# A change to a kernel

A Trainium2 kernel in raw Bass. Each change is traced through the code before it is run; then its result is given, and at the end why.

## The inputs

The reference program's inputs, by name, type and shape:

~~~text
L0_attn_x: float32 [4, 1024, 512]
L0_attn_norm1_w: float32 [512]
L0_attn_wq: float32 [512, 256]
L0_attn_wk: float32 [512, 256]
L0_attn_wv: float32 [512, 512]
L0_attn_w_ig: float32 [512, 8]
L0_attn_b_ig: float32 [8]
L0_attn_w_fg: float32 [512, 8]
L0_attn_b_fg: float32 [8]
L0_attn_w_og: float32 [512, 512]
L0_attn_mh_w: float32 [512]
L0_attn_w_out: float32 [512, 512]
L0_attn_norm2_w: float32 [512]
L0_attn_w_gate: float32 [512, 2048]
L0_attn_w_up: float32 [512, 2048]
L0_attn_w_down: float32 [2048, 512]
L0_ffn_lut: float32 [16]
L0_ffn_gate_idx: int32 [1376, 512]
L0_ffn_up_idx: int32 [1376, 512]
L0_ffn_down_idx: int32 [512, 1376]
~~~

## The kernel

This version passes the check below. Parts that the changes do not touch are left out, as marked.

~~~python
import concourse.bass as bass
from concourse import mybir
from contextlib import ExitStack
import numpy as np
P = 128
D = 512
KT = D // P
H = 8
DQ = 32
DV = 64
VS = DV + 1
G = 2
HG = H // G
BATCH, SEQ = 4, 1024
TOK = 512
NB = TOK // P
HALVES = SEQ // TOK
FF, INTER, LUT = 2048, 1376, 16
NF = -(-INTER // P)
NFP = 12
NM = FF // P
# ... lines 22 to 79 left out
    def __init__(self, sem, per_pass, names, credit=0, ahead=0):
        self.sem, self.per_pass, self.names, self.credit, self.ahead = sem, per_pass, names, credit, ahead
# ... lines 82 to 84 left out
        b, half = at
# ... lines 86 to 93 left out
    def __init__(self, sem, per_pass, names, early, credit=0):
# ... lines 95 to 103 left out
class Tiles:
    def __init__(self, sems, per_pass, done):
        self.gate = Steps(sems["pe_gate"], per_pass, ["done"], credit=done)
        self.up = Steps(sems["pe_up"], per_pass, ["done"], credit=2 + done)
        self.down = Steps(sems["pe_down"], per_pass, ["done"], credit=2 + done)
        self.tanh = Steps(sems["act_tanh"], per_pass, ["done"], credit=done)
        self.hid = Steps(sems["act_hid"], per_pass, ["hi"], credit=done)
        self.gated = Steps(sems["vec_gate"], per_pass, ["done"], credit=1 + done)
        self.hm = Steps(sems["vec_hm"], per_pass, ["done"], credit=1 + done)
        self.low = Steps(sems["pool_hid"], per_pass, ["lo"], credit=1 + done)
def program(nc, x, w_attn, w_gates, norm1, b_gates, mh_w, norm2, w_mlp, lut, idx, out):
# ... lines 115 to 117 left out
    with ctx:
        def sb(name, shape, dt=f32):
            return ctx.enter_context(nc.sbuf_tensor(name, shape, dt))
        def sem(name):
            return ctx.enter_context(nc.semaphore(name))
# ... lines 123 to 130 left out
        WQ = [sb(f"qk_w_{s}", [P, KT, D], f32r) for s in ("hi", "lo")]
        with nc.sbuf_tensor("look_w", [P, 16, D], f32) as look_w:
# ... lines 133 to 135 left out
        WVO = [sb(f"vo_w_{s}", [P, 2, KT, D], f32r) for s in ("hi", "lo")]
        WO = [sb(f"out_w_{s}", [P, KT, D], f32r) for s in ("hi", "lo")]
# ... lines 138 to 142 left out
        with nc.sbuf_tensor("first_rows", [P, 12, D], f32) as first_rows:
            pass
        W3 = sb("gud", [P, 2, 3, 2, D], f32r)
        XN = [sb(f"xn_{i}", [P, NB, D]) for i in range(2)]
        XH = [[sb(f"act{i}_{s}", [P, KT, TOK], f32r) for s in ("hi", "lo")] for i in range(2)]
        th = sb("th", [P, TOK])
        hm = sb("hm", [P, TOK])
# ... lines 150 to 155 stand in the diff
        va = sb("va", [P, NB * H * VS + P - VS])
        qbd = sb("qbd", [P, HG, P])
        ar = sb("ar", [P, HG, P])
# ... lines 159 to 173 left out
        tf = sb("tf", [P, NB, H])
        ef = sb("ef", [P, NB, H])
        st6 = sb("st6", [P, NB, 6])
# ... lines 177 to 182 stand in the diff
        rh = sb("rh", [P, H])
        ident = sb("ident", [P, P])
        maskd = sb("maskd", [P, P])
# ... lines 186 to 195 left out
        def og(half):
            return XN[1 - half]
        def rows(at):
            o = first_rows[:, 8:12, :] if here(at, SECOND) else XN[1 - at[1]]
# ... lines 200 to 214 left out
        to = [th, hm]
        ix = raw_gu[:, 0, :].rearrange("p (a n) -> p a n", a=2).bitcast(i32)
        yz = raw_gu[:, 1, :].rearrange("p (a n) -> p a n", a=2)
        xn_first = first_rows[:, 0:NB, :]
        ar2, ex2, ct2, qbd2 = [first_rows[:, NB + i, :].rearrange("p (h n) -> p h n", h=HG) for i in range(4)]
        rest = [look_w[:, i * NB:(i + 1) * NB, :] for i in range(4)]
# ... lines 221 to 226 left out
        ACC = [ctx.enter_context(nc.psum_tensor(f"acc{i}", [P, D], f32)) for i in range(NB)]
# ... lines 228 to 235 left out
        ld_dn = [sem(f"ld_dn{i}") for i in range(2)]
# ... lines 237 to 270 left out
        vec_w = sem("vec_w")
# ... lines 272 to 290 left out
        act_qkT = Steps(sem("act_qkT"), NB, ["part", "done"])
        act_v = Steps(sem("act_v"), NB, ["done"])
        act_o = Steps(sem("act_o"), NB, ["done"])
# ... lines 294 to 299 stand in the diff
        vec_o = Steps(sem("vec_o"), NB, ["done"])
        vec_qkT = Steps(sem("vec_qkT"), NB, ["lo"], credit=-NB)
        vec_unit = Steps(sem("vec_unit"), UNITS, ["weights", "before", "heads", "update", "state"])
        vec_norm = Steps(sem("vec_norm"), NB, ["size", "floor", "inverse", "divided", "squares", "sums", "mean", "scaled", "gated"])
        vec_hoT = Steps(sem("vec_hoT"), NB, ["lo"])
        vec_x1 = Steps(sem("vec_x1"), NB, ["x1", "stats", "mv", "ms", "ms2"])
# ... lines 306 to 316 stand in the diff
        pool_norm = Steps(sem("pool_norm"), NB, ["root"])
        pool_x1 = Steps(sem("pool_x1"), NB, ["root"])
        pool_ln = Steps(sem("pool_ln"), 1, ["root", "root1"], ahead=1)
        vec_rest = Steps(sem("vec_rest"), 2 * NB, ["done"], credit=1 - BATCH * HALVES * 2 * NB)
# ... lines 321 to 331 left out
        GHO = Tiles(tile_sems, NF, BATCH * HALVES * (NM - NF))
        POOL_CONSTS = 9
        IDENT_DONE = 3
        FIRST, SECOND, TAIL = (0, 0), (0, 1), (BATCH, 0)
        def here(at, place):
            return isinstance(at[0], int) and at == place
        def previous(at):
            return at[0], at[1] - 1
# ... lines 340 to 375 left out
        def raw_part(m):
            return raw_mlp[:, (0, 2, 1, 3)[m % 4], 0:3 * D].rearrange("p (g n) -> p g n", g=3)
        def pick(at, u, even, odd):
            return odd if here(at, FIRST) and u % 2 else even
        def xt_bank(at, i):
            return ACC[2 + i % 2] if here(at, FIRST) else (B, A, GB, UB)[i]
        def ho_bank(at, i):
            return B if not here(at, FIRST) else UB if i < NB - 1 else GB
        def pj_bank(at, n):
            return ACC[2 + n % 2] if here(at, SECOND) and n < 2 * NB else AB[n % 2]
        def chunk_stored(e, at, i):
            e.wait_ge(st_qk[i], at[0] * (HALVES * 32) + (at[1] * 32 + 32))
# ... lines 388 to 392 left out
        def stack_loaded(at, u):
            return at[0] * (HALVES * NB * 96) + ((at[1] - 1) * NB + u // 2 + 1) * 96
        def max_loaded(at, j):
            return at[0] * (HALVES * NB * 8) + (at[1] * NB // 2 + j // 2 + 1) * 16
        def raw_w(kind, k):
            return XN[1][:, k, :] if kind == 1 else raw_gu[:, k // 2, (k % 2) * D:(k % 2 + 1) * D]
        def w_part(s, kind):
            return WQ[s] if kind == 0 else WVO[s][:, kind - 1, :, :] if kind < 3 else WO[s]
        def loads(of, at, t):
            b, half = at
            if of is MLP:
                return b * (NM * 16) + ((half * NM + t) // 2 + 1) * 16
            done = BATCH * HALVES * (NM - NF) // 2
            return b * (NF * 16) + (done + (half * NF + t) // 2 + 1) * 16
        def slot(of, at, t):
            return (at[1] * (NM if of is MLP else NF) + t) % 2
        PRE = (0, -1)
        def tiles_left(e, steps, at):
            if not here(at, FIRST):
                e.wait_ge(steps.sem, steps.before(previous(at)))
        def wait(e, steps, at, k, name="done"):
            e.wait_ge(steps.sem, steps.of(at, k, name))
        block = ctx.enter_context(nc.Block())
        @block.sync
        def _(sp):
            sp.sem_inc(ld_x[0], 16)
            sp.sem_inc(st_w, 16)
            for i in range(NB):
                sp.sem_inc(st_qk[i], 32)
            for z in range(2):
                sp.sem_inc(st_out[z], 16)
                sp.sem_inc(ld_gu[z], 16 * NM // 2)
                sp.sem_inc(ld_dn[z], 16 * NM // 2)
            for i in (2, 3):
                sp.dma_start(XN[0][:, i, :], x[i * P:(i + 1) * P, :]).then_inc(ld_first[i], 16)
# ... lines 428 to 602 left out
            sp.dma_start(ghost_parts[NF - 1, pad:P, 4 * D:6 * D], va[pad:P, 0:2 * D]).then_inc(st_pad, 16)
            sp.wait_ge(ld_vo[0], 32 + 32 * HALVES * (BATCH - 1))
            sp.wait_ge(ld_vo[1], 32 * HALVES * (BATCH - 1))
            sp.wait_ge(st_xt, 32 * (BATCH * HALVES - 1))
            sp.wait_ge(st_x1, 16 * BATCH * HALVES)
            blocks = [(BATCH + n // HALVES, n % HALVES) for n in range(BATCH * HALVES)]
            for n, at in enumerate(blocks):
                half = at[1]
                for t in range(NF):
# ... lines 612 to 618 left out
                    if t in (1, 2) and n + 1 < len(blocks):
                        if t == 1 and n:
                            wait(sp, GHO.up, blocks[n - 1], NF - 1)
# ... lines 622 to 624 left out
                    if t == 3:
                        if n:
                            wait(sp, vec_out, blocks[n - 1], NB - 1)
                            sp.dma_start(rows_of(out, (n - 1) * TOK), rest[1 - half]).then_inc(st_out[1 - half], 16)
                        else:
                            wait(sp, vec_out, (BATCH, -1), NB - 1)
                            sp.dma_start(rows_of(mlp_rows, (BATCH * HALVES - 1) * TOK), XN[0][:]).then_inc(st_mlp[0], 16)
                    if t == 4:
                        sp.wait_ge(st_out[half], 16 * (n // 2 + 1))
                        sp.dma_start(rest[half], rows_of(x, n * TOK)).then_inc(ld_rest[0], 16)
                    if t == 5:
                        sp.wait_ge(vec_rest.sem, vec_rest.before(at))
                        sp.dma_start(rest[2], rows_of(x1_rows, n * TOK)).then_inc(ld_rest[1], 16)
                    if t == 6:
# ... lines 639 to 641 left out
                        sp.dma_start(rest[3], rows_of(mlp_rows, n * TOK)).then_inc(ld_rest[2], 16)
            last = blocks[-1]
            for i in range(NB):
                first = (BATCH * HALVES - 1) * TOK + i * P
                wait(sp, vec_out, last, i)
                sp.dma_start(out[first:first + P, :], rest[last[1]][:, i, :]).then_inc(st_out[last[1]], 16)
# ... lines 648 to 650 left out
        def _(pe):
            pe.sem_inc(pe_unit.sem, 1)
            pe.sem_inc(MLP.up.sem, 2)
            pe.sem_inc(MLP.down.sem, 2)
# ... lines 655 to 663 left out
            def toks(i):
                return slice(i * P, (i + 1) * P)
            def proj(at, n, begin=0, end=3 * KT):
                kind, i = n // NB, n % NB
                if begin:
# ... lines 669 to 675 stand in the diff
                    pass
                elif n < 2:
                    wait(pe, vec_xT, previous(at), NB - 2 + n, "lo")
                elif n < NB + 2:
                    wait(pe, act_qk, at, n - 2, "k")
                elif n < 2 * NB + 2:
                    wait(pe, act_v, at, n - 2 - NB)
                else:
# ... lines 684 to 689 stand in the diff
                    mm.then_inc((pe_qk, pe_v, pe_o)[kind].sem, 1)
            def transposes(dst, srcs, stage):
                for k, s in enumerate(srcs):
                    mm = pe.transpose(dst[:, k * P:(k + 1) * P], s, ident[:])
                mm.then_inc(stage.sem, 1)
            def q_k_T(at, i):
                wait(pe, act_qk, at, i, "k")
                if i:
                    wait(pe, act_qkT, at, i - 1, "done")
                    if not here(at, FIRST):
                        wait(pe, vec_qkT, at, i - 1, "lo")
# ... lines 701 to 704 left out
            def unit_1(at, u):
# ... lines 706 to 719 left out
                if u % 2 and u >= 3:
                    wait(pe, vec_hoT, at, u // 2 - 1, "lo")
# ... lines 722 to 743 left out
            def ho_T(at, i):
# ... lines 745 to 749 left out
                elif i < NB - 1:
                    wait(pe, vec_hoT, at, i - 1, "lo")
                else:
                    wait(pe, act_qkT, SECOND, NB - 1, "done")
                    wait(pe, vec_qkT, SECOND, NB - 1, "lo")
                f = hn[:, :, :].rearrange("p h d -> p (h d)")
                transposes(ho_bank(at, i), [f[:, k * P:(k + 1) * P] for k in range(KT)], pe_hoT)
            def out_proj(at, i):
                wait(pe, vec_hoT, at, NB - 1, "lo")
# ... lines 759 to 767 left out
                split((ACC[i] if here(at, FIRST) else AB[i % 2])[:], [pair(XH[at[1]], S_, k, toks(i)) for k in range(KT)],
                      [pair(WO, S_, k, S_) for k in range(KT)]).then_inc(pe_out.sem, 1)
            def h2_T(at, i):
# ... lines 771 to 774 left out
                    wait(pe, vec_x1, at, i + 2, "x1")
                else:
                    wait(pe, vec_h2S, at, i - 2, "scaled")
# ... lines 778 to 784 stand in the diff
                    if i >= 2:
                        wait(pe, vec_xT, at, i - 2, "lo")
                elif i < 2:
                    wait(pe, vec_h2S, at, i + 2, "scaled")
                else:
                    wait(pe, MLP.gated if i == 2 else MLP.hm, previous(at), NM - 1)
                transposes(xt_bank(at, i), [src[:, i, k * P:(k + 1) * P] for k in range(KT)], pe_xT)
            def gate(of, at, t, act, stage=None):
                z = slot(of, at, t)
                if of is MLP and here(at, FIRST):
                    pe.wait_ge(mlp_lo[0], t + 1)
                else:
                    pe.wait_ge(ld_gu[z], loads(of, at, t))
                if t == 0 and stage:
                    wait(pe, act_qkT, stage, NB - 1, "done")
                    wait(pe, vec_qkT, stage, NB - 1, "lo")
                else:
                    wait(pe, of.gated, at, t - 1)
                if t == 0:
                    if of is MLP:
                        wait(pe, vec_h2T, at, NB - 1, "lo")
                        if not stage:
                            wait(pe, vec_xT, at, NB - 1, "lo")
                    elif here(at, TAIL):
                        wait(pe, vec_xT, previous(at), NB - 1, "lo")
                    else:
                        n = (at[0] - BATCH) * HALVES + at[1]
                        pe.wait_ge(ld_xt[n % 2], 32 * ((n + 1) // 2))
                    pe.sem_inc(pe_passed, 1)
                split(GB[:], [(W3[:, z, 0, 0, toks(k)], W3[:, z, 0, 1, toks(k)]) for k in range(KT)],
                      [pair(act, S_, k, S_) for k in range(KT)]).then_inc(of.gate.sem, 1)
            def up(of, at, t, act, stage=None):
                z = slot(of, at, t)
                if t == 0 and stage:
                    wait(pe, vec_rows, stage, 0, "factors")
                else:
# ... lines 821 to 826 stand in the diff
                    pe.wait_ge(vec_out.sem, vec_out.before(at))
                    if here(at, FIRST):
                        wait(pe, vec_h2S, at, NB - 1, "scaled")
                if of is MLP and here(at, FIRST):
                    pe.wait_ge(mlp_lo[1], t + 1)
                else:
                    pe.wait_ge(ld_dn[z], loads(of, at, t))
                wait(pe, of.hid, at, t, "hi")
                for i in range(NB):
                    for n in range(2):
                        pe.matmul(ACC[i][:], HH[0][:, toks(i)], W3[:, z, 2, n, :], start=t == 0 and n == 0, stop=False)
                wait(pe, of.low, at, t, "lo")
                for i in range(NB):
                    mm = pe.matmul(ACC[i][:], HH[1][:, toks(i)], W3[:, z, 2, 0, :], start=False, stop=t == last)
                mm.then_inc(of.down.sem, 1)
# ... lines 842 to 853 stand in the diff
                wait(pe, act_gates, at, 0, "logits")
                pe.sem_inc(pe_passed, 1)
                for i in range(NB):
                    mm = pe.transpose(UB[:, i * 4 * H:(i + 1) * 4 * H], gts(at)[:, toks(i)], ident[0:4 * H, 0:4 * H])
                mm.then_inc(pe_gates.sem, 1)
            def gate_rows(at):
                wait(pe, act_gates, at, 0, "log")
                if here(at, SECOND):
                    wait(pe, vec_hoT, FIRST, NB - 2, "lo")
                pe.sem_inc(pe_passed, 1)
                for i in range(NB):
                    mm = pe.transpose(UB[0:40, toks(i)], gt[:, i, :], ident[:])
                mm.then_inc(pe_gates.sem, 1)
            def factors(at):
                wait(pe, act_gates, at, 0, "exps")
                wait(pe, vec_rows, at, 0, "a")
                pe.sem_inc(pe_passed, 1)
# ... lines 871 to 978 left out
            for b in range(1, BATCH):
                for half in range(HALVES):
# ... lines 981 to 984 left out
            for n in range(BATCH * HALVES):
                at = (BATCH + n // HALVES, n % HALVES)
                for t in range(NF):
                    gate(GHO, at, t, XH[at[1]])
                    up(GHO, at, t, XH[at[1]])
# ... lines 990 to 996 stand in the diff
                wait(act, pe_xT, at, i)
                if not here(at, PRE) and not here(at, FIRST):
                    wait(act, MLP.up, previous(at), NM - 1)
                act.activation(XH[1 - at[1] % 2][0][:, :, i * P:(i + 1) * P], xt_bank(at, i)[:].rearrange("p (k n) -> p k n", k=KT),
                               ACT.Copy).then_inc(act_xT.sem, 1)
            def tanh(of, at, t, stage=None):
# ... lines 1003 to 1005 left out
                act.wait_ge(of.hm.sem, of.hm.of(at, t, "done") - 1)
                act.activation(th[:], GB[:], ACT.Tanh, scale=0.5).then_inc(of.tanh.sem, 1)
            def hid(of, at, t):
# ... lines 1009 to 1014 stand in the diff
                act.wait_ge(ld_const, 16 * 4)
                act.wait_ge(ld_wg, 16)
                for k in range(KT):
                    act.activation(WG[:, k, 0, :], raw_dn[:, k * 2 * H:(k + 1) * 2 * H], ACT.Copy, scale=n1[:, k:k + 1])\
                        .then_inc(act_w, 1)
            def weights_hi(kind):
                for k in range(KT):
                    if kind == 1:
                        act.wait_ge(ld_wv[k // 2], 16)
                    else:
                        act.wait_ge(ld_wr[k // 2], (16, 0, 32, 48)[kind])
                    if kind < 3:
                        act.activation(w_part(0, kind)[:, k, :], raw_w(kind, k), ACT.Copy, scale=n1[:, k:k + 1]).then_inc(act_w, 1)
                    else:
                        act.activation(w_part(0, kind)[:, k, :], raw_w(kind, k), ACT.Copy).then_inc(act_w, 1)
            def mlp_hi_(m, part):
                z = m % 2
                act.wait_ge(ld_mlp[m % 4], 16 * (m // 4 + 1))
                if m >= 2:
                    act.wait_ge((st_gu, st_dn)[part][z], 16 * (m // 2))
                    wait(act, (MLP.up, MLP.down)[part], FIRST, m - 2)
                kinds = slice(2, 3) if part else slice(0, 2)
                act.activation(W3[:, z, kinds, 0, :], raw_part(m)[:, kinds, :], ACT.Copy).then_inc(mlp_hi[part], 1)
# ... lines 1038 to 1047 left out
            def look_step(at, n, what):
# ... lines 1049 to 1070 left out
                else:
# ... lines 1072 to 1075 left out
                    ins = act.activation(level_of(n, what), bit0(), ACT.Identity, bias=lt[:, 2 * what:2 * what + 1],
                                         scale=ld[:, what:what + 1])
                ins.then_inc(look_act, 1)
                if what == "z" and n + 1 < (LEFT if here(at, TAIL) else PER_PAIR):
                    if n:
                        act.wait_ge(look_act, in_act(at, n - 1, "m3"))
                        act.wait_ge(look_b0, count(at, PER_PAIR, n))
                        act.sem_inc(act_passed, 1)
                    load_idx(at, n + 1)
            def upper(at, n):
                act.wait_ge(look_vec, in_vec(at, n, STEPS_V))
                if n > span_of(look_kind(at))[0]:
                    pair_stored(act, at, n - 1)
                act.activation(pair[:, 0, :].bitcast(f32r), level_of(n, 2), ACT.Copy).then_inc(ghost_hi, 1)
# ... lines 1090 to 1098 stand in the diff
                wait(act, pe_gates, at, 0, "logits")
                if here(at, SECOND):
                    wait(act, vec_o, FIRST, NB - 1)
                act.activation(gts(at)[:, :], UB[0:4 * H, :], ACT.Copy).then_inc(act_gates.sem, 1)
            def gate_logs(at):
                wait(act, vec_rows, at, 0, "biased")
                act.activation(gt[:, :, 0:H], gn2[:, :, 0:H], ACT.Tanh, scale=1 / CAP).then_inc(act_gates.sem, 1)
                act.activation(tf[:, :, :], gn2[:, :, H:], ACT.Tanh, scale=1 / CAP).then_inc(act_gates.sem, 1)
                wait(act, act_gates, at, 0, "tanh_f")
                act.activation(ef[:, :, :], tf[:, :, :], ACT.Exp, scale=-CAP).then_inc(act_gates.sem, 1)
                wait(act, act_gates, at, 0, "exp")
                act.activation(gt[:, :, 32:40], ef[:, :, :], ACT.Ln, bias=1.0).then_inc(act_gates.sem, 1)
            def gate_rows(at):
                wait(act, pe_gates, at, 0, "rows")
                if here(at, FIRST):
                    act.wait_ge(vec_w, 3 * KT)
# ... lines 1115 to 1118 left out
                act.activation(rows(at)[1], UB[32:40, :], ACT.Copy).then_inc(act_gates.sem, 1)
            def exps(at):
# ... lines 1121 to 1123 left out
                act.activation(rwe[96:96 + H, :], rows(at)[2], ACT.Copy).then_inc(act_gates.sem, 1)
# ... lines 1125 to 1128 left out
            def load_max(at, j):
                if j == 0:
                    act.wait_ge(st_max, at[0] * (HALVES * 16) + (at[1] * 16 + 16))
# ... lines 1132 to 1135 left out
            def qk(at, i):
# ... lines 1137 to 1143 left out
                act.activation(qn(at, i), bank[:, 0:H * DQ], ACT.Copy, scale=R1[:, 1, i:i + 1]).then_inc(act_qk.sem, 1)
                act.activation(kn_(at)[:, i, :], bank[:, H * DQ:], ACT.Copy, scale=R1[:, 0, i:i + 1]).then_inc(act_qk.sem, 1)
            def qkT_(at, i):
                wait(act, pe_qkT, at, i)
                both = GB[:, :].rearrange("p (z g n) -> p z g n", z=2, g=G)
                if here(at, FIRST):
                    for z in range(2):
                        act.activation(qkT_first[:, z, :, i * P:(i + 1) * P], both[:, z], ACT.Copy).then_inc(act_qkT.sem, 1)
# ... lines 1152 to 1154 left out
                act.activation(part_rows(at, i)[0], GB[:], ACT.Copy).then_inc(act_qkT.sem, 1)
                act.activation(qT[:, :, i * P:(i + 1) * P], both[:, 0], ACT.Copy).then_inc(act_qkT.sem, 1)
            def store_qk(at, i):
                if here(at, FIRST):
                    return
                wait(act, vec_qkT, at, i, "lo")
# ... lines 1161 to 1163 left out
            def v(at, i):
# ... lines 1165 to 1167 left out
                act.activation(va_(at)[:, i * H * VS:(i + 1) * H * VS].rearrange("p (h d) -> p h d", h=H)[:, :, 0:DV],
                               pj_bank(at, NB + i)[:].rearrange("p (h d) -> p h d", h=H), ACT.Copy,
                               scale=r1[at[1]][:, 0, i:i + 1]).then_inc(act_v.sem, 1)
# ... lines 1171 to 1215 left out
            def qbd_(at, u):
# ... lines 1217 to 1220 left out
                for h in range(HG):
                    act.activation(pick(at, u, qbd, qbd2)[:, h, :], qkT_first[:, 0, g, j * P:(j + 1) * P], ACT.Copy,
                                   scale=bdm[:, h:h + 1]).then_inc(act_qbd.sem, 1)
            def unit(at, u):
# ... lines 1225 to 1233 left out
                for h in range(HG):
                    ins = act.activation(pick(at, u, ex, ex2)[:, h, :], mq[:, j % 2, g * HG + h, :], ACT.Exp,
                                         bias=rn[:, c + h:c + h + 1], scale=-1.0)
# ... lines 1237 to 1241 left out
            def units_first():
# ... lines 1243 to 1283 left out
                for i in range(NB):
# ... lines 1285 to 1287 left out
                    act.activation(XH[0][0][:, :, i * P:(i + 1) * P], ct[:, :, :] if i % 2 else qbd[:, :, :],
                                   ACT.Copy).then_inc(act_h2T.sem, 1)
# ... lines 1290 to 1294 left out
            def tiles(at):
                mb = previous(at)
                stage = None if here(at, TAIL) else at
                def h2_T(i):
                    wait(act, vec_h2S, at, i, "scaled")
                    wait(act, pe_out, at, i)
                    act.activation(XH[at[1]][0][:, :, i * P:(i + 1) * P], ct[:, :, :] if i % 2 else qbd[:, :, :],
                                   ACT.Copy).then_inc(act_h2T.sem, 1)
                for t in range(NM):
# ... lines 1304 to 1319 left out
                    if looks(at) and not stage:
                        if t == 0:
                            act.wait_ge(ld_vo[0], 32 + 32 * HALVES * (BATCH - 1))
                            act.wait_ge(ld_vo[1], 32 * HALVES * (BATCH - 1))
# ... lines 1324 to 1332 left out
                if stage:
                    for i in range(NB):
                        x_T(at, i)
                hid(MLP, mb, NM - 1)
# ... lines 1337 to 1339 left out
            for b in range(1, BATCH):
                for half in range(HALVES):
# ... lines 1342 to 1346 left out
            tiles(TAIL)
            for n in range(BATCH * HALVES):
# ... lines 1349 to 1355 stand in the diff
                dve.sem_inc(steps.sem, 1)
            def ln_stats(at, xs, par, loads):
                if not here(at, PRE):
                    dve.wait_ge(ld_x[par], loads)
                for i in range(NB):
                    if here(at, PRE):
                        dve.wait_ge(ld_first[i], 16)
                    dve.bn_stats(st6[:, i, :], xs[:, i, :]).then_inc(vec_ln.sem, 1)
                wait(dve, vec_ln, at, 0, f"stats{NB - 1}")
                dve.sem_inc(vec_passed, 1)
                for i in range(NB):
                    dve.bn_aggr(mv[:, i, :], st6[:, i, :]).then_inc(vec_ln.sem, 1)
# ... lines 1368 to 1383 stand in the diff
            def gates_lo():
                for k in range(KT):
                    dve.wait_ge(act_w, k + 1)
                    dve.scalar_tensor_tensor(WG[:, k, 1, :], raw_dn[:, k * 2 * H:(k + 1) * 2 * H], n1[:, k:k + 1],
                                             WG[:, k, 0, :].bitcast(f32), ALU.mult, ALU.subtract).then_inc(vec_w, 1)
            def weights_lo(kind, ks=range(KT)):
                for k in ks:
                    dve.wait_ge(act_w, (kind + 1) * KT + k + 1)
                    dve.scalar_tensor_tensor(w_part(1, kind)[:, k, :], raw_w(kind, k), n1[:, k:k + 1],
# ... lines 1393 to 1412 stand in the diff
            def const(ins):
                nonlocal n
                n += 1
                ins.then_inc(vec_const, 1)
            const(dve.tensor_reduce(bdm[:], ident[:].rearrange("p (h d) -> p h d", h=HG), AX.X, ALU.add))
            const(dve.tensor_copy(rep[:, :, :], ident[0:H, 0:H].unsqueeze(2).to_broadcast([H, H, DQ])))
            const(dve.tensor_scalar(mhb[:], mhb[:], 0.5, None, ALU.mult))
            const(dve.tensor_tensor(ld[:], lt[:, 1::2], lt[:, 0::2], ALU.subtract))
            weights_lo(1)
# ... lines 1422 to 1435 left out
            def choose(at, n, q):
# ... lines 1437 to 1441 left out
                dve.sem_inc(vec_passed, 1)
                dve.copy_predicated(level_of(n, lower), mask_of(n, k).bitcast(i32), level_of(n, upper)).then_inc(look_vec, 1)
            def gated(of, at, t):
                wait(dve, of.tanh, at, t)
                dve.scalar_tensor_tensor(th[:], th[:], 1.0, GB[:], ALU.add, ALU.mult).then_inc(of.gated.sem, 1)
            def product(of, at, t):
                wait(dve, of.up, at, t)
                wait(dve, of.gated, at, t)
                dve.wait_ge(of.low.sem, of.low.of(at, t, "lo") - 1)
                dve.scalar_tensor_tensor(hm[:], th[:], 0.5, UB[:], ALU.mult, ALU.mult).then_inc(of.hm.sem, 1)
            def x1_(at, i):
# ... lines 1453 to 1458 left out
                wait(dve, vec_x1, at, i, "stats")
                dve.sem_inc(vec_passed, 1)
                dve.bn_aggr(mv[:, i, :], st6[:, i, :]).then_inc(vec_x1.sem, 1)
                wait(dve, vec_x1, at, i, "mv")
                dve.scalar_tensor_tensor(ve[:, i:i + 1], mv[:, i, 0:1], mv[:, i, 0:1], mv[:, i, 1:2],
                                         ALU.mult, ALU.add).then_inc(vec_x1.sem, 1)
                wait(dve, vec_x1, at, i, "ms")
                dve.tensor_scalar(ve[:, i:i + 1], ve[:, i:i + 1], EPS_RMS, None, ALU.add).then_inc(vec_x1.sem, 1)
            def h2_(at, i):
                wait(dve, pool_x1, at, i, "root")
                if i == 3 and not here(at, FIRST):
                    wait(dve, pe_h2T, at, 0)
                dve.tensor_scalar((h2_rows0 if here(at, FIRST) else h2_rows)[i], XN[at[1]][:, i, :], rs[:, i:i + 1], None,
                                  ALU.mult).then_inc(vec_h2.sem, 1)
            def h2_scale(at, i):
                wait(dve, pe_h2T, at, i)
                if i >= 2:
                    wait(dve, act_h2T, at, i - 2, "hi")
                    wait(dve, vec_h2T, at, i - 2, "lo")
                dst = ct if i % 2 else qbd
                src = ACC[i] if here(at, FIRST) else AB[i % 2]
                dve.tensor_tensor(dst[:, :, :], src[:].rearrange("p (k n) -> p k n", k=KT),
                                  n2[:].unsqueeze(2).to_broadcast([P, KT, P]), ALU.mult).then_inc(vec_h2S.sem, 1)
# ... lines 1482 to 1525 left out
            def gate_factors(at):
# ... lines 1527 to 1534 left out
                row(at, "bound", dve.tensor_tensor(rw[64:64 + H, :], g_, mx[:, 1:], ALU.subtract))
# ... lines 1536 to 1539 left out
            def open_gate(at, i):
# ... lines 1541 to 1546 left out
                dve.scalar_tensor_tensor(og(at[1])[:, i, :], to[i % 2][:], 1.0, mhb[:], ALU.add, ALU.mult)\
                    .then_inc(vec_o.sem, 1)
            def qkT_lo(at, i):
                wait(dve, act_qkT, at, i, "done")
                high, low = part_rows(at, i)
                dve.tensor_tensor(low, GB[:], high.bitcast(f32), ALU.subtract).then_inc(vec_qkT.sem, 1)
# ... lines 1553 to 1560 stand in the diff
                    qkT_lo(at, 1)
                    dve.wait_ge(st_mlp[1 - at[1]], at[0] * 16)
                gate_sum(at)
# ... lines 1564 to 1569 left out
                if here(at, FIRST):
                    x_T(FIRST, 0)
                    x_T(FIRST, 1)
                row_factors(at)
                if here(at, FIRST):
                    x_T(FIRST, 2)
                    x_T(FIRST, 3)
# ... lines 1577 to 1584 left out
            def weights(at, u):
# ... lines 1586 to 1590 left out
                dve.tensor_tensor(pick(at, u, ct, ct2)[:, :, :],
                                  pick(at, u, B, ACC[1])[:].rearrange("p (h n) -> p h n", h=HG),
                                  pick(at, u, ex, ex2)[:, :, :], ALU.mult).then_inc(vec_unit.sem, 1)
            def unit_2(at, u):
# ... lines 1595 to 1598 left out
                dve.tensor_tensor(tt[:, :, :], pick(at, u, B, ACC[1])[:, 0:HG * VS].rearrange("p (h n) -> p h n", h=HG),
                                  factor(j, 0, g * HG, HG, VS), ALU.mult).then_inc(vec_unit.sem, 1)
                wait(dve, vec_unit, at, u, "before")
                dve.tensor_tensor(hr[:, g * HG:(g + 1) * HG, :],
                                  pick(at, u, A, ACC[0])[:].rearrange("p (h n) -> p h n", h=HG)[:, :, 0:VS],
                                  tt[:, :, :], ALU.add).then_inc(vec_unit.sem, 1)
            def unit_3(at, u):
# ... lines 1606 to 1609 left out
                dve.scalar_tensor_tensor(kvc[:, g, :], kvc[:, g, :], rn[:, c:c + 1], pick(at, u, A, ACC[0])[:, 0:VS],
                                         ALU.mult, ALU.add).then_inc(vec_unit.sem, 1)
                wait(dve, vec_unit, at, u, "update")
                dve.tensor_tensor(kv[:, g, :, :], kvc[:, g, :].unsqueeze(1).to_broadcast([P, HG, VS]),
                                  bdm[:].unsqueeze(2).to_broadcast([P, HG, VS]), ALU.mult).then_inc(vec_unit.sem, 1)
# ... lines 1615 to 1695 left out
            def tiles(at):
# ... lines 1697 to 1701 left out
                for t in range(NM):
# ... lines 1703 to 1723 left out
                    if not stage and t == 0:
                        dve.wait_ge(ld_vo[0], 32 + 32 * HALVES * (BATCH - 1))
                        dve.wait_ge(ld_vo[1], 32 * HALVES * (BATCH - 1))
# ... lines 1727 to 1750 left out
                    if looks(at) and t >= (UNITS if stage else 0):
                        look_up(at, steps_taken(look_kind(at), t))
                    if stage:
# ... lines 1754 to 1762 stand in the diff
                    x_T(at, i)
                wait(dve, MLP.down, mb, NM - 1)
                dve.wait_ge(st_x1, b * (16 * HALVES) + (16 * half + 16))
                for i in range(NB):
                    dve.tensor_copy(XN[half][:, i, :], ACC[i][:]).then_inc(vec_out.sem, 1)
            def add_ghosts(at):
                half = at[1] % 2
                wait(dve, GHO.down, at, NF - 1)
                wait(dve, vec_rest, at, 2 * NB - 1)
                for i in range(NB):
                    dve.tensor_tensor(rest[half][:, i, :], rest[half][:, i, :], ACC[i][:], ALU.add).then_inc(vec_out.sem, 1)
            ln_stats(FIRST, xn_first, 1, 16)
# ... lines 1775 to 1777 left out
            for b in range(1, BATCH):
                for half in range(HALVES):
# ... lines 1780 to 1784 left out
            for n in range(BATCH * HALVES):
                at = (BATCH + n // HALVES, n % HALVES)
                half = at[1]
                for t in range(NF):
                    gated(GHO, at, t)
                    product(GHO, at, t)
                    if t == 0 and n == 0:
                        wait(dve, MLP.down, (BATCH, -1), NM - 1)
                        for i in range(NB):
                            dve.tensor_copy(XN[0][:, i, :], ACC[i][:]).then_inc(vec_out.sem, 1)
                    elif t == 0:
                        add_ghosts(previous(at))
                    if t in (8, 9):
                        if t == 8:
                            for z in range(3):
                                dve.wait_ge(ld_rest[z], 16 * (n + 1))
                        for i in range(NB):
                            if t == 9:
# ... lines 1803 to 1809 stand in the diff
            def const(ins):
                nonlocal done
                done += 1
# ... lines 1813 to 1825 left out
            def root(dst, src, n, stage):
                pool.tensor_tensor(dst, src, half_pow[:, 0:n], ALU.pow).then_inc(stage.sem, 1)
            def ln_root(at):
                wait(pool, vec_ln, at, 0, "ve")
                root(rs[:], ve[:], NB, pool_ln)
            def ln_root1(at, par):
                wait(pool, vec_ln, at, 0, "ve1")
# ... lines 1833 to 1837 left out
            pool.sem_inc(MLP.low.sem, 1)
            def out_weights_lo():
                for z in range(2):
                    pool.wait_ge(act_w, 4 * KT + 2 * z + 2)
                    pool.tensor_tensor(WO[1][:, 2 * z:2 * z + 2, :].rearrange("p k n -> p (k n)"), raw_gu[:, z, :],
                                       WO[0][:, 2 * z:2 * z + 2, :].rearrange("p k n -> p (k n)").bitcast(f32),
                                       ALU.subtract).then_inc(pool_w, 1)
            def mlp_lo_(m, part):
                z = m % 2
                pool.wait_ge(mlp_hi[part], m + 1)
                for g in (2,) if part else (0, 1):
                    ins = pool.tensor_tensor(W3[:, z, g, 1, :], raw_part(m)[:, g, :], W3[:, z, g, 0, :].bitcast(f32),
                                             ALU.subtract)
                ins.then_inc(mlp_lo[part], 1)
            def lower(at, n):
                pool.wait_ge(ghost_hi, count(at, PER_PAIR, n + 1))
                pool.tensor_tensor(pair[:, 1, :].bitcast(f32r), level_of(n, 2), pair[:, 0, :], ALU.subtract)\
                    .then_inc(ghost_lo, 1)
            def x1_root(at, i):
                wait(pool, vec_x1, at, i, "ms2")
                root(rs[:, i:i + 1], ve[:, i:i + 1], 1, pool_x1)
# ... lines 1859 to 1864 stand in the diff
                                   ALU.add).then_inc(pool_mq.sem, 1)
            def vw_(at, u):
                j, g = u // G, u % G
# ... lines 1868 to 1875 left out
                pool.tensor_tensor(vw[:, u % 2, :, :], va_(at)[:, c:c + HG * VS].rearrange("p (h n) -> p h n", h=HG),
                                   rn[:, f:f + HG].unsqueeze(2).to_broadcast([P, HG, VS]), ALU.mult)\
                    .then_inc(pool_vw.sem, 1)
            def norm_root(at, j):
                wait(pool, vec_norm, at, j, "mean")
                root(rh[:], sm[:], H, pool_norm)
# ... lines 1882 to 1906 left out
            def tiles(at):
# ... lines 1908 to 1943 left out
                hid(MLP, mb, NM - 1)
            units_first()
            tiles(SECOND)
            for b in range(1, BATCH):
                for half in range(HALVES):
                    tiles((b, half))
            wait(pool, pe_unit, (BATCH, -1), UNITS - 1, "state")
# ... lines 1951 to 1958 stand in the diff
           L0_attn_w_down, L0_ffn_lut, L0_ffn_gate_idx, L0_ffn_up_idx, L0_ffn_down_idx):
    import concourse.bacc as bacc
# ... lines 1961 to 1996 left out
~~~

## The check

Each version is built for the chip and then run in the instruction-level simulator with its race detector on. The run must end, and the outputs must be finite and agree with the reference within bounds. A version can fail by a data race, a semaphore race, a deadlock, NaN or inf, wrong values, a read of memory that it has not written, or a refusal by the build. The simulator fills memory that was never written with NaN and refuses most reads of bytes that still belong to an earlier tile.

## Change 1, to the kernel above

~~~diff
--- before.py
+++ after.py
@@ -150,6 +150,7 @@
         with nc.sbuf_tensor("kn_first", [P, NB, H * DQ], f32) as kn_first:
             pass
         HH = [sb(f"hidden_{s}", [P, TOK], f32r) for s in ("hi", "lo")]
+        HL = [XH[0][s][:, 0, :] for s in range(2)]
         qT = sb("qT", [P, G, TOK])
         stack = sb("stack", [P, 2, 2, HG * P], f32r)
         kn = sb("kn", [P, NB, H * DQ])
@@ -177,6 +178,7 @@
         mv = sb("mv", [P, NB, 2])
         ve = sb("ve", [P, NB])
         rs = sb("rs", [P, NB])
+        shift = sb("shift", [P, NB // 2])
         r1 = [sb(f"r1_{i}", [P, 3, NB]) for i in range(2)]
         nm = sb("nm", [P, H])
         sm = sb("sm", [P, H])
@@ -294,6 +296,8 @@
         act_unit = Steps(sem("act_unit"), UNITS, ["exp"])
         act_hoT = Steps(sem("act_hoT"), NB, ["hi"])
         act_h2T = Steps(sem("act_h2T"), NB, ["hi"])
+        act_xn = sem("act_xn")
+        vec_shift = sem("vec_shift")
         act_xT = Steps(sem("act_xT"), NB, ["hi"], ahead=NB)
         ROWS = ["natural", "summed", "scaled", "biased", "m0", "g0", "cum", "a", "max", "inter", "keys", "bound", "carry", "factors"]
         vec_rows = Steps(sem("vec_rows"), 1, ROWS)
@@ -306,11 +310,12 @@
         vec_h2 = Steps(sem("vec_h2"), NB, ["done"])
         vec_h2S = Steps(sem("vec_h2S"), NB, ["scaled"])
         vec_h2T = Steps(sem("vec_h2T"), NB, ["lo"], credit=1)
-        LN = [f"stats{i}" for i in range(NB)] + [f"mv{i}" for i in range(NB)] + ["ve", "r2", "vr", "ve1"] \
-            + [f"xn{i}" for i in range(NB)] + ["r1q", "r1h"]
+        LN = [f"stats{i}" for i in range(NB)] + [f"mv{i}" for i in range(NB)] + ["ve"] \
+            + [f"xn{i}" for i in range(NB)] + ["r2", "vr", "ve1", "r1q", "r1h"]
         vec_ln = Steps(sem("vec_ln"), 1, LN, ahead=1)
         vec_xT = Steps(sem("vec_xT"), NB, ["lo"], ahead=NB)
         vec_out = Steps(sem("vec_out"), NB, ["done"], credit=1)
+        pe_last = sem("pe_last")
         pool_mq = Steps(sem("pool_mq"), NB, ["done"])
         act_qbd = Steps(sem("act_qbd"), UNITS, ["h0", "h1", "h2", "h3"])
         pool_vw = Steps(sem("pool_vw"), UNITS, ["done"])
@@ -669,7 +674,8 @@
                     pass
                 elif i == 0:
                     if here(at, FIRST):
-                        pe.wait_ge(vec_w, (kind + 2) * KT)
+                        if kind:
+                            pe.wait_ge(vec_w, (kind + 2) * KT)
                     elif kind and looks(at):
                         pe.wait_ge(ld_vo[kind - 1], at[0] * 64 + (32 * at[1] - 32))
                 if begin:
@@ -684,6 +690,8 @@
                     wait(pe, act_o, at, n - 2 - 2 * NB)
                 for c in range(begin, end):
                     k, (a, w) = c // 3, ((0, 0), (0, 1), (1, 0))[c % 3]
+                    if here(at, FIRST) and n == 0 and c % 3 == 0:
+                        pe.wait_ge(vec_w, KT + k + 1)
                     mm = pe.matmul(pj_bank(at, n)[:], XH[at[1]][a][:, k, toks(i)], w_part(w, kind)[:, k, :],
                                    start=c == 0, stop=c == 3 * KT - 1)
                 if end == 3 * KT:
@@ -778,7 +786,13 @@
                 f = (h2_rows0 if here(at, FIRST) else h2_rows)[i]
                 transposes(ACC[i] if here(at, FIRST) else AB[i % 2], [f[:, k * P:(k + 1) * P] for k in range(KT)], pe_h2T)
             def x_T(at, i, src):
-                wait(pe, vec_ln, at, 0, f"xn{i}")
+                if here(at, PRE):
+                    if i % 2:
+                        pe.wait_ge(act_xn, i // 2 + 1)
+                    else:
+                        wait(pe, vec_ln, at, 0, f"xn{i}")
+                else:
+                    wait(pe, vec_ln, at, 0, f"xn{i}")
                 if here(at, PRE):
                     pass
                 elif here(at, FIRST):
@@ -821,6 +835,15 @@
                     wait(pe, of.hm, at, t - 1)
                 split(UB[:], [(W3[:, z, 1, 0, toks(k)], W3[:, z, 1, 1, toks(k)]) for k in range(KT)],
                       [pair(act, S_, k, S_) for k in range(KT)]).then_inc(of.up.sem, 1)
+            def down_last(at):
+                z = slot(GHO, at, NF - 1)
+                pe.wait_ge(ld_dn[z], loads(GHO, at, NF - 1))
+                wait(pe, GHO.hid, at, NF - 1, "hi")
+                wait(pe, GHO.low, at, NF - 1, "lo")
+                for i in range(NB):
+                    for n in range(2):
+                        pe.matmul(ACC[i][:], HL[0][:, toks(i)], W3[:, z, 2, n, :], start=False, stop=False)
+                    pe.matmul(ACC[i][:], HL[1][:, toks(i)], W3[:, z, 2, 0, :], start=False, stop=True).then_inc(pe_last, 1)
             def down(of, at, t, last):
                 z = slot(of, at, t)
                 if t == 0:
@@ -842,12 +865,14 @@
             def gates(at):
                 if here(at, FIRST):
                     pe.wait_ge(vec_w, KT)
-                wait(pe, vec_xT, previous(at), NB - 1, "lo")
+                wait(pe, act_xT, previous(at), NB - 1, "hi")
                 tiles_left(pe, MLP.hm, at)
                 if here(at, SECOND):
                     wait(pe, vec_rows, FIRST, 0, "factors")
                 for k in range(KT):
                     pe.matmul(UB[0:4 * H, :], WG[:, k, :, :], XH[at[1]][0][:, k, :], start=k == 0, stop=False)
+                wait(pe, vec_xT, previous(at), NB - 1, "lo")
+                for k in range(KT):
                     mm = pe.matmul(UB[0:2 * H, :], WG[:, k, 0, :], XH[at[1]][1][:, k, :], start=False, stop=k == KT - 1)
                 mm.then_inc(pe_gates.sem, 1)
             def natural(at):
@@ -990,7 +1015,7 @@
                     of, place, k = behind
                     down(of, place, k, NM - 1 if of is MLP else NF - 1)
                     behind = (GHO, at, t)
-            down(GHO, at, NF - 1, NF - 1)
+            down_last(at)
         @block.scalar
         def _(act):
             def x_T(at, i):
@@ -1009,6 +1034,9 @@
                 wait(act, of.hm, at, t)
                 act.wait_ge(of.down.sem, of.down.of(at, t, "done") - 1)
                 act.activation(HH[0][:], hm[:], ACT.Copy).then_inc(of.hid.sem, 1)
+            def hid_last(at):
+                wait(act, GHO.hm, at, NF - 1)
+                act.activation(HL[0], hm[:], ACT.Copy).then_inc(GHO.hid.sem, 1)
             def load_idx(at, n):
                 act.dma_start(ix[:, n % 2, :], part_of(idx, at, n, D)).then_inc(ld_idx[n % 2], 16)
             def gates_hi():
@@ -1090,9 +1118,13 @@
             for i in (0, 1):
                 act.dma_start(XN[0][:, i, :], x[i * P:(i + 1) * P, :]).then_inc(ld_first[i], 16)
             gates_hi()
-            weights_hi(0)
+            act.wait_ge(vec_shift, 1)
+            for i in (1, 3):
+                act.activation(XN[0][:, i, :], XN[0][:, i, :], ACT.Identity, bias=shift[:, i // 2:i // 2 + 1],
+                               scale=rs[:, i:i + 1]).then_inc(act_xn, 1)
             for i in range(NB):
                 x_T(PRE, i)
+            weights_hi(0)
             weights_hi(1)
             act.wait_ge(vec_const, 4)
             def logits(at):
@@ -1349,7 +1381,10 @@
                 at = (BATCH + n // HALVES, n % HALVES)
                 for t in range(NF):
                     tanh(GHO, at, t)
-                    hid(GHO, at, t)
+                    if n == BATCH * HALVES - 1 and t == NF - 1:
+                        hid_last(at)
+                    else:
+                        hid(GHO, at, t)
         @block.vector
         def _(dve):
             for steps in (vec_out, vec_h2T, vec_rest, MLP.hm, MLP.gated):
@@ -1368,16 +1403,23 @@
                 wait(dve, vec_ln, at, 0, f"mv{NB - 1}")
                 dve.tensor_scalar(ve[:], mv[:, :, 1], EPS_LN, None, ALU.add).then_inc(vec_ln.sem, 1)
             def ln_square(at):
-                wait(dve, pool_ln, at, 0, "root")
                 dve.tensor_tensor(ve[:], rs[:], rs[:], ALU.mult).then_inc(vec_ln.sem, 1)
                 wait(dve, vec_ln, at, 0, "r2")
                 dve.tensor_tensor(ve[:], ve[:], mv[:, :, 1], ALU.mult).then_inc(vec_ln.sem, 1)
                 wait(dve, vec_ln, at, 0, "vr")
                 dve.tensor_scalar(ve[:], ve[:], EPS_RMS, None, ALU.add).then_inc(vec_ln.sem, 1)
-            def ln_apply(at, xs, par):
+            def ln_apply(at, xs):
+                wait(dve, pool_ln, at, 0, "root")
+                if here(at, PRE):
+                    dve.scalar_tensor_tensor(shift[:], mv[:, 1::2, 0], -1.0, rs[:, 1::2], ALU.mult, ALU.mult)\
+                        .then_inc(vec_shift, 1)
                 for i in range(NB):
+                    if here(at, PRE) and i % 2:
+                        dve.sem_inc(vec_ln.sem, 1)
+                        continue
                     dve.tensor_scalar(xs[:, i, :], xs[:, i, :], mv[:, i, 0:1], rs[:, i:i + 1], ALU.subtract, ALU.mult)\
                         .then_inc(vec_ln.sem, 1)
+            def ln_scales(at, par):
                 wait(dve, pool_ln, at, 0, "root1")
                 dve.tensor_scalar(r1[par][:, 1, :], r1[par][:, 0, :], QSCALE, None, ALU.mult).then_inc(vec_ln.sem, 1)
                 dve.tensor_scalar(r1[par][:, 2, :], r1[par][:, 0, :], 0.5, None, ALU.mult).then_inc(vec_ln.sem, 1)
@@ -1393,20 +1435,17 @@
                                              w_part(0, kind)[:, k, :].bitcast(f32), ALU.mult, ALU.subtract).then_inc(vec_w, 1)
             ln_stats(PRE, XN[0], 0, 16)
             dve.wait_ge(ld_const, 16 * 4)
+            ln_apply(PRE, XN[0])
             gates_lo()
             ln_square(PRE)
-            ln_apply(PRE, XN[0], 0)
             def x_T(at, i):
                 wait(dve, act_xT, at, i, "hi")
                 dve.tensor_tensor(XH[1 - at[1] % 2][1][:, :, i * P:(i + 1) * P], xt_bank(at, i)[:].rearrange("p (k n) -> p k n", k=KT),
                                   XH[1 - at[1] % 2][0][:, :, i * P:(i + 1) * P].bitcast(f32), ALU.subtract).then_inc(vec_xT.sem, 1)
-            x_T(PRE, 0)
-            weights_lo(0, [0])
-            x_T(PRE, 1)
-            weights_lo(0, [1])
-            x_T(PRE, 2)
-            x_T(PRE, 3)
-            weights_lo(0, [2, 3])
+            for i in range(NB):
+                x_T(PRE, i)
+            weights_lo(0)
+            ln_scales(PRE, 0)
             dve.wait_ge(pool_const, POOL_CONSTS)
             dve.wait_ge(ld_mh, 16)
             n = 0
@@ -1553,8 +1592,9 @@
             def front(at):
                 gate_sums(at)
                 if here(at, FIRST):
+                    ln_apply(FIRST, xn_first)
                     ln_square(FIRST)
-                    ln_apply(FIRST, xn_first, 1)
+                    ln_scales(FIRST, 1)
                     weights_lo(2)
                 else:
                     qkT_lo(at, 0)
@@ -1754,9 +1794,10 @@
                         if t == 11:
                             ln_stats(at, XN[1 - half], 1 - half, b * 16 + (16 + 16 * half))
                         if t == 12:
+                            ln_apply(at, XN[1 - half])
                             ln_square(at)
                         if t == 13:
-                            ln_apply(at, XN[1 - half], 1 - half)
+                            ln_scales(at, 1 - half)
                 if not stage:
                     return
                 for i in range(NB):
@@ -1803,7 +1844,10 @@
                                 wait(dve, vec_rest, at, i)
                             dve.tensor_tensor(rest[half][:, i, :], rest[half][:, i, :], rest[t - 6][:, i, :], ALU.add)\
                                 .then_inc(vec_rest.sem, 1)
-            add_ghosts(at)
+            wait(dve, vec_rest, at, 2 * NB - 1)
+            for i in range(NB):
+                dve.wait_ge(pe_last, i + 1)
+                dve.tensor_tensor(rest[half][:, i, :], rest[half][:, i, :], ACC[i][:], ALU.add).then_inc(vec_out.sem, 1)
         @block.gpsimd
         def _(pool):
             done = 0
@@ -1859,6 +1903,9 @@
             def hid(of, at, t):
                 wait(pool, of.hid, at, t, "hi")
                 pool.tensor_tensor(HH[1][:], hm[:], HH[0][:].bitcast(f32), ALU.subtract).then_inc(of.low.sem, 1)
+            def hid_last(at):
+                wait(pool, GHO.hid, at, NF - 1, "hi")
+                pool.tensor_tensor(HL[1], hm[:], HL[0].bitcast(f32), ALU.subtract).then_inc(GHO.low.sem, 1)
             def mq_(at, j):
                 pool.wait_ge(ld_max[j % 2], max_loaded(at, j))
                 pool.tensor_tensor(mq[:, j % 2, :, :], mq[:, j % 2, :, :], maskd[:].unsqueeze(1).to_broadcast([P, H, P]),
@@ -1951,8 +1998,12 @@
             pool.memset(va[:, 0:2 * D], 0.0).then_inc(pool_pad, 1)
             tiles(TAIL)
             for n in range(BATCH * HALVES):
+                at = (BATCH + n // HALVES, n % HALVES)
                 for t in range(NF):
-                    hid(GHO, (BATCH + n // HALVES, n % HALVES), t)
+                    if n == BATCH * HALVES - 1 and t == NF - 1:
+                        hid_last(at)
+                    else:
+                        hid(GHO, at, t)
 _INS = ["x", "w_attn", "w_gates", "norm1", "b_gates", "mh_w", "norm2", "w_mlp", "lut", "idx"]
 def kernel(L0_attn_x, L0_attn_norm1_w, L0_attn_wq, L0_attn_wk, L0_attn_wv, L0_attn_w_ig, L0_attn_b_ig, L0_attn_w_fg,
            L0_attn_b_fg, L0_attn_w_og, L0_attn_mh_w, L0_attn_w_out, L0_attn_norm2_w, L0_attn_w_gate, L0_attn_w_up,
~~~

### Trace

1. The diff, hunk by hunk.
   - `HL` aliases `XH[0][s][:, 0, :]`.
   - New SBUF `shift` [P, 2]; new semaphores `act_xn`, `vec_shift`, `pe_last`.
   - `LN` names are reordered, so xn0..3 come before r2, vr, ve1.
   - `proj`: for FIRST and n = 0, `vec_w` is waited per k.
   - PE `x_T` at PRE: odd blocks wait on `act_xn`.
   - `down_last` is new and increments `pe_last` per ACC bank.
   - `gates`: hi matmuls into UB follow `act_xT`; the `vec_xT` wait moves below them.
   - ACT: `hid_last`; rows 1 and 3 of `XN[0]` are normalised on ACT; `weights_hi(0)` goes after `x_T(PRE)`.
   - DVE: `ln_apply` is split from `ln_scales`, with a new order at PRE, FIRST, t = 12 and t = 13.
   - DVE tail: adds per bank behind `pe_last`.
   - Pool: `hid_last`.

2. Does the `LN` order match the DVE's increments? There are 18 names as before: stats 1-4, mv 5-8, ve 9, xn 10-13, r2 14, vr 15, ve1 16, r1q 17, r1h 18. PRE runs `ln_stats`, `ln_apply`, `gates_lo` (other semaphore), `ln_square`, `ln_scales`: 9, then 13, 16, 18. FIRST runs apply, square, scales. In tiles, t = 12 does apply and square, and t = 13 does scales. The counts agree. `ln_square` lost its root wait, but `ln_apply` holds it just before on the same queue, so the overwrite of `ve` still follows the pool's read.

3. Is `shift` legal and ordered? `mv[:, 1::2, 0]` and `rs[:, 1::2]` are both [P, 2], and so is `shift`. The DVE waits for the pool root first. ACT waits `vec_shift` ≥ 1, which brings the root and all four `ld_first` waits with it. ACT then writes rows 1 and 3 in place, and the DVE skips those rows. The next pool write of `rs` comes after `ln_stats(FIRST)`, behind the DVE's `x_T(PRE)` waits on ACT. Closed.

4. What do the skipped rows do on `vec_ln`? `dve.sem_inc(vec_ln.sem, 1)` stands directly after the `tensor_scalar` of xn0. PE waits ≥ 10 for xn0 and ≥ 12 for xn2. The Trainium skill, on PSUM, separates sequencer instructions, semaphore operations among them, from engine instructions: the sequencer waits only for dispatch of earlier ones. From 9, the `sem_inc` for xn1 can make 10 while xn0 is still being written. Likewise two `sem_inc`s plus xn0 make 12 with xn2 in flight. This is an exposure: the PE transpose may read `XN[0][:, 0, :]` too early. Whether the simulator lets the increment overtake is not settled by the printed lines.

5. Does the reordered startup deadlock? ACT: `gates_hi`, `vec_shift` wait, rows 1 and 3, `x_T(PRE)`, `weights_hi(0)`. DVE: shift, xn0, xn2, `gates_lo` (needs act_w 1..4, already issued by ACT), `ln_square`, `x_T(PRE)`, `weights_lo(0)` (needs act_w 5..8, which ACT reaches after its `x_T`). No cycle. The order of `act_w` and `vec_w` increments is unchanged: gates 4, then kind 0 up to 8.

6. Does `proj` still see its weights? For n = 0, k = 0 waits `vec_w` ≥ 5, and k = 3 waits 8. The lo write for k follows its hi copy, so both halves are covered. n = 1..3 follow on the in-order PE queue. Closed.

7. `gates` at FIRST. Before the change, PE waited `vec_xT` of PRE, block 3, "lo" ahead of the first matmul. Now it waits `act_xT` block 3 "hi", and runs `pe.matmul(UB[0:4 * H, :], ..., start=k == 0` for four k before the `vec_xT` wait. The data it reads, `XH[0][0]`, is indeed only the ACT half. Who else uses UB at that time? `xt_bank(PRE, 3)`: `here(PRE, FIRST)` is false because (0, -1) is not (0, 0), so the bank is `(B, A, GB, UB)[3]`, which is UB.

8. The reader of that bank: DVE `x_T(PRE, 3)` does `wait(dve, act_xT, at, i, "hi")`, then `tensor_tensor` with `xt_bank(at, i)` as input. It reads all of UB after exactly the increment that releases PE. Could another wait in `gates` hold PE back? `vec_w` ≥ KT is met by `gates_lo`, which precedes the DVE's `x_T`. `tiles_left` does nothing at FIRST. The SECOND clause does not apply. So PE writes UB partitions 0-31 while the DVE reads UB for the lo half. The writes also destroy the transposed values that the subtraction still needs.

9. Could an earlier PE instruction close it? `proj(at, 1)` waits `vec_xT` block 3, so a call of it before `gates(FIRST)` would. The call order is in left-out lines. The printed `vec_w` ≥ KT wait in `gates` asks only for the gate weights. It would be redundant behind `proj`, which needed 2·KT in the old code and needs 8 at its last k now, so `gates` is meant to come first.

10. Other blocks. At SECOND, `x_T(FIRST, 3)` uses ACC[3], so UB is free of it. At (1, 0) and later, `xt_bank` is UB again. `tiles_left` there covers MLP.hm, while the DVE's `x_T` runs after the tiles, so the same pair is open again.

11. Is `HL` free at the tail? The last block is n = 7, (7, 1), which uses XH[1]. XH[0] was last read by PE in block 6, and no load follows block 7. ACT waits for hm of (7, 10), which is behind `up` of (7, 10) on the in-order PE. Pool waits for hid, and `down_last` waits for both. Closed.

12. The `pe_last` adds: each ACC[i] is a [P, 512] fp32 tensor, one whole bank. The Trainium skill says matmuls complete in program order, so `pe_last` ≥ i + 1 means bank i is final, and PE is then in another bank. `start=False` continues the sum begun at t = 0. `vec_rest` is waited before the loop. The final store still waits on `vec_out`. Closed.

13. Weighing. The riskiest change is the moved `vec_xT` wait: it guarded not only the lo operand but also bank UB. Released by one semaphore, PE's write and the DVE's read have no order between them, and the Trainium skill makes such an overlap in one bank and quadrant a collision. The bare increments on `vec_ln` are a second opening that could show as a semaphore race or as an early read. The forecast is an unordered access to UB at the first `gates`.

Verdict before the run: it fails with a data race (chance of passing: 9 in 100).

### Result

The version failed with a semaphore race.

~~~text
SemaphoreRace: PE (I-1773) waits for semaphore $204 vec_ln >= 10, which can be met by DVE (I-18861) (incremented it to 1), DVE (I-18863) (incremented it to 2), DVE (I-18865) (incremented it to 3), DVE (I-18867) (incremented it to 4), DVE (I-18870) (incremented it to 5), DVE (I-18871) (incremented it to 6), DVE (I-18872) (incremented it to 7), DVE (I-18873) (incremented it to 8), DVE (I-18875) (incremented it to 9), DVE (I-18879) (incremented it to 10) and also by DVE (I-18861) (incremented it to 1), DVE (I-18863) (incremented it to 2), DVE (I-18865) (incremented it to 3), DVE (I-18867) (incremented it to 4), DVE (I-18870) (incremented it to 5), DVE (I-18871) (incremented it to 6), DVE (I-18872) (incremented it to 7), DVE (I-18873) (incremented it to 8), DVE (I-18875) (incremented it to 9), DVE (I-18880) (incremented it to 11): on hardware the wait may pass after either.
~~~

## Trying a fix

Step 4 found this: PE's `vec_ln` >= 10 for xn0 races with the bare `sem_inc` I-18880 reaching 11 beside I-18879. Each `sem_inc` needs a wait on its preceding apply. Separately, steps 7 and 8's UB overlap needs the `vec_xT` wait before the hi matmuls.

~~~diff
--- before.py
+++ after.py
@@ -866,5 +866,5 @@
                 if here(at, FIRST):
                     pe.wait_ge(vec_w, KT)
-                wait(pe, act_xT, previous(at), NB - 1, "hi")
+                wait(pe, vec_xT, previous(at), NB - 1, "lo")
                 tiles_left(pe, MLP.hm, at)
                 if here(at, SECOND):
@@ -872,5 +872,4 @@
                 for k in range(KT):
                     pe.matmul(UB[0:4 * H, :], WG[:, k, :, :], XH[at[1]][0][:, k, :], start=k == 0, stop=False)
-                wait(pe, vec_xT, previous(at), NB - 1, "lo")
                 for k in range(KT):
                     mm = pe.matmul(UB[0:2 * H, :], WG[:, k, 0, :], XH[at[1]][1][:, k, :], start=False, stop=k == KT - 1)
@@ -1416,4 +1415,5 @@
                 for i in range(NB):
                     if here(at, PRE) and i % 2:
+                        wait(dve, vec_ln, at, 0, f"xn{i - 1}")
                         dve.sem_inc(vec_ln.sem, 1)
                         continue
~~~

The increments to 11 and 13 now follow waits for 10 and 12, so neither can stand in for xn0 or xn2, and all later counts stay. `gates` writes UB only after the DVE has read it. Both new waits are met by earlier work, so no cycle is expected. The remaining risk lies in left-out readers affected by the reordered startup or by the tail alias; a pass is more likely than not. Chance of passing: 73 in 100.

The patched version passed the check.

The run confirms the patched version as a whole, not on a chip. The waits on `xn0` and `xn2` cure the `vec_ln` fault. No run tested the `gates` hunk alone: its need at FIRST rests on left-out call order, which the try did not say. It takes back that hunk of the change: at no block can the hi matmuls now run ahead of the DVE's lo pass. Another bank in `xt_bank` at PRE would be another place to mend FIRST, but it would leave the later blocks that use UB as they are.

## Why change 1 failed

The rule is that an increment which a wait did not count, and which could otherwise stand in for one that it counted, is safe only if ordered after the wait or after the increments it counted. By the Trainium skill on PSUM, a sequencer increment waits only for dispatch of earlier engine work. A chip would be harmed, because PE could transpose `XN[0]` rows not yet normalised. Before the change, every xn increment was attached to its `tensor_scalar`.

The trace in hindsight. Step 4 held the cause, with correct counts 10 and 12, but ended "Whether the simulator lets the increment overtake is not settled by the printed lines", and step 13 ranked it second. The check itself lists a semaphore race as a failure, and the skill sentence that step 4 cites already allows the overtaking, so no more was needed. This PE wait also comes before the first `gates`, which needs all of `x_T(PRE)`. Step 2 said "The counts agree", which tests totals only and not which instruction gives each unit.

Steps 7 to 10 named a second fault on UB, which the message does not report; no run confirms it. By the printed lines it stands at FIRST if `gates` is called before `proj(at, 0)`, and that call order is in left-out lines. Step 10 says that the pair "is open again" at (1, 0) and later; that too holds only if `gates` precedes `proj(at, 1)` there, which the printed lines do not show. The patched version does not have it either way, since the `vec_xT` wait again precedes the first matmul in `gates`.

To carry over. When a skipped compute step is replaced by a bare `sem_inc` on the same semaphore, check that it is ordered after the earlier engine increments, as by a wait on them, or after every wait that it could help to meet too early; matching totals do not show that a threshold is met by the intended write.
